# A change to a kernel

A Trainium2 kernel in Tile for eight cores. Each change is traced through the code before it is run; then its result is given, and at the end why.

## The inputs

From the reference program:

~~~python
kernel_name = 'mk_xattn_seq_d2_seqx_r4_04096b'
~~~

The reference program's inputs, by name, type and shape, before any split over the cores:

~~~text
x: bfloat16 [32, 112, 320]
ctx_2048: bfloat16 [32, 375, 512]
fside_S_0: bfloat16 [112]
L0_xattn_Wq: bfloat16 [320, 320]
L0_xattn_Wk: bfloat16 [320, 512]
L0_xattn_Wv: bfloat16 [320, 512]
L0_xattn_Wk_ip: bfloat16 [320, 512]
L0_xattn_Wv_ip: bfloat16 [320, 512]
L0_xattn_Wo: bfloat16 [320, 320]
L0_xattn_bo: bfloat16 [320]
L1_xattn_W_q: bfloat16 [320, 320]
L1_xattn_W_k: bfloat16 [512, 320]
L1_xattn_W_v: bfloat16 [512, 320]
L1_xattn_W_k_ip: bfloat16 [512, 320]
L1_xattn_W_v_ip: bfloat16 [512, 320]
L1_xattn_W_out: bfloat16 [320, 320]
L1_xattn_b_out: bfloat16 [320]
~~~

## The kernel

This version passes the check below. Parts that the changes do not touch are left out, as marked.

~~~python
import ml_dtypes
import numpy as np
from concourse import mybir
import concourse.bass as bass
F32 = mybir.dt.float32
BF = mybir.dt.bfloat16
AF = mybir.ActivationFunctionType
ALU = mybir.AluOpType
AX = mybir.AxisListType
I32 = mybir.dt.int32
SH = ("core_a", "core_b", "hbm")
NB, S, C, T, E, H = 4, 112, 320, 375, 512, 20
TXT0, TXT1 = 77, 371
KP = 400
OFF = (0, 128, 192)
ROWS0 = (128, 128, 119)
# ... lines 17 to 22 stand in the diff
def _tables():
    p = np.arange(128)
    k = p % 32
    ident = np.eye(128)
    bones = (p[:, None] // 16 == p[None, :] // 16)
    b4 = ((k >= 16) & (k < 20)) * 1.0
    def strip(cols):
        t = np.zeros((128, 72))
        for c, v in cols.items():
            t[:, c] = v
        return t
    mt = (p < 77) * 1.0
    ss = [strip({31: mt, 32: 1 - mt}), strip({32: 1.0}), strip({31: 1.0, 39: 1.0}), strip({31: 1.0}), strip({31: b4})]
# ... lines 36 to 38 left out
    s0 = sel(lambda r, c, g: r == 2 * g + c // 16)
    s1 = sel(lambda r, c, g: ((r == g) & (c < 16)) | ((r == 8 + g) & (c >= 16) & (c < 20)))
    s4 = sel(lambda r, c, g: (r == g) & (c >= 16) & (c < 20))
    tb = np.concatenate([bones, ident] + ss + [s0, s1, s4], 1).astype(np.float32).astype(ml_dtypes.bfloat16)
    mA = (p // 16 % 2 == 0) * 1.0
    fl = np.where((k >= 8) & (k < 13), 1e-12, 1.0)
    tf = np.stack([mA, 1 - mA, mt, 1 - mt, 0.25 * b4, b4, fl], 1)
    return np.ascontiguousarray(tb), np.ascontiguousarray(tf.astype(np.float32))
def kernel(tc, ins, outs):
# ... lines 48 to 55 left out
    def pool(name, bufs=1, psum=False):
# ... lines 57 to 62 left out
    wk = pool("wk", 2)
    vp = pool("vp", 2)
    pp = pool("pp", 16)
    kp0 = pool("kp0", 2)
    prp = pool("prp", 6)
    psc = pool("psc", 1, True)
    pacc = pool("pacc", 1, True)
    pgen = pool("pgen", 4, True)
    def ct(shape, dt, name):
        return cst.tile(shape, dt, name=name)
    tb = ct([128, tb_np.shape[1]], BF, "tb")
    tf = ct([128, tf_np.shape[1]], F32, "tf")
    bones, ident = tb[:, 0:128], tb[:, 128:256]
    def strip(i, first):
        o = 256 + 72 * i + 31 - first
        return tb[:, o:o + 32]
# ... lines 79 to 91 left out
    ctxT = ct([128, 4, 1536], BF, "ctxT")
# ... lines 93 to 99 left out
    e0, e1, e2, e3 = [pair_tile(f"e{i}") for i in range(4)]
# ... lines 101 to 105 left out
    xT = sqT("xT", xf, 448)
    WqT = sqT("WqT", ins["L0_xattn_Wq"], C)
    WviT = wT(e1[:, 0], ins["L0_xattn_Wv_ip"])
    WvT = wT(e1[:, 1], ins["L0_xattn_Wv"])
# ... lines 110 to 121 left out
    Wki1 = wload(e2[:, 0], ins["L1_xattn_W_k_ip"])
    Wk1 = wload(e2[:, 1], ins["L1_xattn_W_k"])
    Wv1 = wload(e3[:, 0], ins["L1_xattn_W_v"])
    Wvi1 = wload(e3[:, 1], ins["L1_xattn_W_v_ip"])
    Wq1 = ct([128, 3, C], BF, "Wq1")
    nc.sync.dma_start(out=Wq1[:, 0:2, :], in_=ins["L1_xattn_W_q"][0:256, :].rearrange("(k p) c -> p k c", p=128))
    nc.sync.dma_start(out=Wq1[:, 2, :], in_=ins["L1_xattn_W_q"][192:320, :])
    Wout = ct([128, 5, C], BF, "Wout")
# ... lines 130 to 134 left out
    bout = ct([1, C], BF, "bout")
    nc.sync.dma_start(out=bout[:], in_=ins["L1_xattn_b_out"][:].unsqueeze(0))
    mbc = ct([128, S], BF, "mbc")
    nc.sync.dma_start(out=mbc[:], in_=ins["fside_S_0"][:].unsqueeze(0).broadcast_to([128, S]))
    KT1 = ct([128, 3, NB, KP], BF, "KT1")
    nc.gpsimd.memset(KT1[:, :, :, T:KP], 0.0)
    V1 = ct([128, NB, 3, H, 32], BF, "V1")
    nc.gpsimd.memset(V1[:, :, :, :, 20:32], 0.0)
    U = ct([128, NB, 3, T + 1], BF, "U")
    xTb = ct([128, 3, 448], BF, "xTb")
    x1T = ct([128, 3, 448], BF, "x1T")
    WoT = ct([128, 5, C], BF, "WoT")
    q2 = [ct([128, 3, NB, 2, S], BF, f"q2_{l}") for l in range(2)]
    thr = [ct([128, NB, 3], F32, f"thr{l}") for l in range(2)]
    qmx = [ct([128, NB, 3], F32, f"qmx{l}") for l in range(2)]
    res = ct([S, NB, C], BF, "res")
    def gen():
        return pgen.tile([128, 512], F32, name="gen")
    cnt = [0]
    def evac(o, i, eng=None):
        if eng is None:
            cnt[0] += 1
            eng = "a" if cnt[0] % 2 else "v"
        if eng == "a":
            nc.scalar.activation(o, i, AF.Copy)
        else:
            nc.vector.tensor_copy(o, i)
    def kproj(dst, W, b, t0, t1, mc):
        g = gen()
        n = t1 - t0
        for kc in range(4):
            nc.tensor.matmul(g[:, 0:n], W[:, kc, OFF[mc]:OFF[mc] + 128], ctxT[:, kc, b * T + t0:b * T + t1],
                             start=kc == 0, stop=kc == 3)
        nc.vector.tensor_copy(dst[:, mc, t0:t1], g[:, 0:n])
    def kproj0(dst, b, mc):
        g = gen()
        for t0, t1, W in ((0, TXT0, WkT), (TXT0, T, WkiT)):
            for kc in range(4):
                nc.tensor.matmul(g[:, t0:t1], W[:, kc, OFF[mc]:OFF[mc] + 128], ctxT[:, kc, b * T + t0:b * T + t1],
                                 start=kc == 0, stop=kc == 3)
        nc.vector.tensor_copy(dst[:, mc, 0:T], g[:, 0:T])
    def vproj(W, b, tk):
        g = gen()
        for kc in range(4):
# ... lines 179 to 196 stand in the diff
                lo = 64 if kc == 2 else 0
                nc.tensor.matmul(g[:, mc * S:(mc + 1) * S], W[lo:128, kc, OFF[mc]:OFF[mc] + 128],
                                 src[lo:128, kc, b * S:(b + 1) * S], start=kc == 0, stop=kc == 2)
        gq = g[:, 0:3 * S]
        sq = wk.tile([128, 3 * S], BF, name="sq")
        nc.scalar.activation(sq[:], gq, AF.Square)
# ... lines 203 to 213 stand in the diff
    G_R = (0, 2, 0, 2, 2)
    GO = (0, 2, 1, 3, 4)
    class Scores:
        def __init__(self, l):
            self.l = l
        def pair(self, b, blks, K):
            ps = psc.tile([128, 2, 512], F32, name="ps")
            p = pp.tile([128, 2, 2, 224], BF, name="p")
            n = len(blks)
            for s, (g, tk) in enumerate(blks):
                mc, r0 = G_MC[g], G_R[g]
                for r in range(2):
                    lo = 32 * (r0 + r)
                    nc.tensor.matmul(ps[:, r, s * 224:(s + 1) * 224],
                                     K[lo:lo + 32, mc, tk * 128:(tk + 1) * 128],
                                     q2[self.l][lo:lo + 32, mc, b, :, :], start=True, stop=True)
            src = ps[:, :, 0:224 * n].rearrange("p r (s q) -> p s r q", s=n)
            if self.l:
                nc.scalar.activation(p[:, 0:n], src, AF.Exp, scale=0.25, bias=mC1[:])
            else:
                nc.scalar.activation(p[:, 0:n], src, AF.Exp, scale=0.25)
            return [(k, (p, s)) for s, k in enumerate(blks)]
    mC1 = ct([128, 1], F32, "mC1")
    nc.gpsimd.memset(mC1[:], -C1)
    def pv(acc, c0, blocks, rows, stat, first=None, **kw):
        for tk in range(3):
            p, s = blocks[tk]
            n = rows[tk]
            for j in range(4):
                st = tk == 0 if first is None else (first and tk == 0)
                nc.tensor.matmul(acc[32 * j:32 * j + 32, c0:c0 + S], stat(tk, j)[0:n],
                                 p[0:n, s, j // 2, (j % 2) * S:(j % 2 + 1) * S], start=st, stop=tk == 2,
                                 tile_position=(0, 32 * j), skip_group_check=first is not None)
    def spread(i, F, g, o):
# ... lines 248 to 260 stand in the diff
        t = wk.tile(shp, F32, name=name + "t")
        nc.vector.tensor_scalar(y[:].bitcast(I32), x.bitcast(I32), 1, None, ALU.arith_shift_right)
        nc.vector.tensor_scalar(y[:].bitcast(I32), y[:].bitcast(I32), -1, 0x5F3759DF, ALU.mult, ALU.add)
        for o in (y[:], out):
            nc.vector.scalar_tensor_tensor(t[:], x, -0.5, y[:], ALU.mult, ALU.mult)
            nc.vector.tensor_tensor(t[:], t[:], y[:], ALU.mult)
            nc.vector.scalar_tensor_tensor(o, t[:], 1.5, y[:], ALU.add, ALU.mult)
    wo_e = shr.tile([128, 3, H, 2, 16], BF, name="wo_e", tag="big")
    nc.gpsimd.memset(wo_n[64:128, 2, :], 0.0)
    for cc in range(3):
# ... lines 271 to 339 stand in the diff
            for cc in range(3):
                n = 64 if cc == 2 else 128
                nc.tensor.transpose(t[:, cc * 128:cc * 128 + n], wo_e[0:n, cc, 4 * g:4 * g + 4].rearrange("p h u d -> p (h u d)"),
                                    ident[0:n, 0:n])
            evac(WoT[:, g, :], t[:, 0:C])
# ... lines 345 to 350 stand in the diff
        nc.vector.tensor_tensor(sqS[:], ipc, ipc, ALU.mult)
        gn = gen()
        for kc in range(4):
            nc.tensor.matmul(gn[:, 0:16], ones128[:], sqS[:, kc].rearrange("p b t -> p (b t)"), start=kc == 0, stop=kc == 3)
        nm = wk.tile([128, 16], F32, name="nm")
        nc.vector.tensor_scalar(nm[:], gn[:, 0:16], 1e-24, None, ALU.max)
        nr = wk.tile([128, 16], F32, name="nr")
# ... lines 358 to 379 stand in the diff
            n = T - k * 128
            for kc in range(4):
                nc.tensor.matmul(g[:, 0:n], ctxT[:, kc, a:a + 128], ctxT[:, kc, a:a + n], start=kc == 0, stop=kc == 3)
            m = min(128, n)
            nc.vector.tensor_copy(U[:, b, k, k * 128:k * 128 + m], g[:, 0:m])
            if n > 128:
# ... lines 386 to 523 stand in the diff
    def flags():
        fl = wk.tile([128, 2, NB, 3], F32, name="fl")
        for l in range(2):
            nc.vector.tensor_tensor(fl[:, l], qmx[l][:], thr[l][:], ALU.is_gt)
        fr = wk.tile([128, 1], F32, name="fr")
        nc.vector.tensor_reduce(fr[:], fl[:].rearrange("p l b m -> p (l b m)"), AX.X, ALU.max)
        fb = wk.tile([128, 1], BF, name="fb")
        nc.vector.tensor_copy(fb[:], fr[:])
        g = gen()
        nc.tensor.matmul(g[0:1, 0:128], fb[:], ident, start=True, stop=True)
        nc.vector.tensor_reduce(fr[0:1], g[0:1, 0:128], AX.X, ALU.max)
        nc.vector.tensor_copy(myf[:], fr[0:1].broadcast_to([1, 16]))
    def flags_send():
        with tc.collective(replica_groups=[list(range(8))], shared_outs=[allf[:]], sems=1) as cc:
            (recv,) = cc.sems
            cc.remote_dma_broadcast_einops(allf[:], myf[:], remote_sem=recv, repeat="R p f -> S p R f")
            cc.wait_inc(recv, 16, acquire=[allf[:]])
# ... lines 541 to 571 stand in the diff
            (recv,) = cc.sems
            cc.remote_dma_broadcast_einops(every[b][:], src[:, b, :], remote_sem=recv, repeat="R p f -> S p R f")
            cc.wait_inc(recv, 16, acquire=[every[b][:]])
        nc.sync.dma_start(out=out[:, :, :].rearrange("(r b) s c -> b s r c", b=NB)[b], in_=every[b][:])
    flags_send()
    for b in range(NB):
        send(res, b)
    for cm in reversed(pools[2:]):
        cm.__exit__(None, None, None)
    flag = nc.values_load(flag_i[0:1, 0:1], min_val=0, max_val=1)
    with tc.If(flag > 0):
        exact_path(tc, ins, send, tb_d, tf_d)
    for cm in reversed(pools[:2]):
        cm.__exit__(None, None, None)
def exact_path(tc, ins, send, tb_d, tf_d):
    nc = tc.nc
    pools = []
    def pool(name, bufs=1, psum=False):
        cm = tc.psum_pool(name=name, bufs=bufs) if psum else tc.sbuf_pool(name=name, bufs=bufs)
        pools.append(cm)
        return cm.__enter__()
    cst = pool("x_cst")
    wk = pool("x_wk", 2)
    ps = pool("x_ps", 2, True)
    def ct(shape, name, dt=BF):
        return cst.tile(shape, dt, name="x_" + name)
    def wt(shape, name, dt=BF):
        return wk.tile(shape, dt, name="x_" + name)
    def bank(name="x_g", dt=F32):
        return ps.tile([128, 512], F32, name=name) if dt == F32 else ps.tile([128, 1024], BF, name=name)
    ident = ct([128, 128], "ident")
# ... lines 603 to 638 left out
    res = ct([S, NB, C], "res")
# ... lines 640 to 668 left out
        ob = wt([128, 1, C], "ob")
# ... lines 670 to 682 left out
        xT = transposed(wt([128, 3, S], "xT"), xn, S, C)
# ... lines 684 to 696 left out
        x1 = wt([128, 1, C], "x1")
        finish_layer(o[0:S, 0:C], W0["o"], bias[0], xn[0:S, 0, :], x1[0:S, 0, :])
        xT = transposed(wt([128, 3, S], "xT"), x1, S, C)
        V = natural(W1["v"], cT, 0, TXT1, "va")
# ... lines 701 to 703 left out
        sq = wt([S, E], "sq", F32)
# ... lines 705 to 751 left out
~~~

## The check

Each version is built for the chip and then run in the instruction-level simulator with its race detector on. The run must end, and the outputs must be finite and agree with the reference within bounds. A version can fail by a data race, a semaphore race, a deadlock, NaN or inf, wrong values, a read of memory that it has not written, or a refusal by the build. The simulator fills memory that was never written with NaN and refuses most reads of bytes that still belong to an earlier tile. Tile gives a tile its slot at its first write; tiles of one tag take their slots in the order in which the code first writes them, while other ready work may be reordered; a deadlock over slots is found when the kernel is built. The race detector takes semaphore waits and drains, with what follows from them, as order. Queue order serves between TensorE's matmuls and transposes, except in the row-tile case below; on another engine it does not order a compute instruction's write after an earlier compute instruction's read, whatever the distance. It also counts as data races, when nothing orders them, two engines on one PSUM bank and 32-partition quadrant, reads included; two matmuls from different row tiles of one tiling mode into one bank and quadrant; and two Pool instructions in which different Q7 cores both read or both write the same 16 partitions, the cores being counted from each operand's start partition. A wait on an engine's compute instruction covers its earlier compute instructions. Most reads of SBUF or PSUM bytes last written under another tensor's name are refused, padding included.

## Change 1, to the kernel above

~~~diff
--- before.py
+++ after.py
@@ -17,6 +17,11 @@
 ROWS1 = (128, 128, 115)
 LIM0 = (4.0 * 60.0) ** 2
 LIM1 = (4.0 * 37.0) ** 2
+RK0, RX, RV0, RWO, RL1 = 4000.0, 7000.0, 10000.0, 14000.0, 22000.0
+RC = (5000.0, 12000.0, 16000.0, 20000.0)
+DUE0 = (11000.0, 28000.0, 62000.0, 96000.0)
+DUE1 = (42000.0, 76000.0, 110000.0, 130000.0)
+SLACK = 60.0
 C1 = 6.0
 def input_shard_spec():
     return {"x": (SH, None, None), "ctx_2048": (SH, None, None)}
@@ -179,18 +184,19 @@
             a = b * T + tk * 128
             nc.tensor.matmul(g[:, 0:C], ctxT[:, kc, a:a + 128], W[:, kc, :], start=kc == 0, stop=kc == 3)
         return g[:, 0:C].rearrange("p (h d) -> p h d", h=H)
-    def limits(l, b, K):
+    def lim_a(l, b, K):
         m = wk.tile([128, 3], F32, name="mabs")
         nc.vector.tensor_reduce(m[:], K[:, :, 0:T], AX.X, ALU.max, apply_absolute_value=True)
         m2 = wk.tile([128, 4], BF, name="m2")
         nc.vector.tensor_tensor(m2[:, 0:3], m[:], m[:], ALU.mult)
+        return m2
+    def lim_b(l, b, m2):
         g = gen()
         nc.tensor.matmul(g[:, 0:3], bones, m2[:, 0:3], start=True, stop=True)
         r = thr[l][:, b, :]
         nc.vector.tensor_scalar(r, g[:, 0:3], (1.0 / LIM0, 1.0 / LIM1)[l], 1e-20, ALU.mult, ALU.add)
         nc.vector.reciprocal(r, r)
-        return r
-    def qproj(l, b, W, src, lim):
+    def q_a(l, b, W, src):
         g = gen()
         for mc in range(3):
             for kc in range(3):
@@ -203,11 +209,13 @@
         qs = wk.tile([128, 3, 2, S], BF, name="qs")
         for e in range(2):
             nc.scalar.activation(qs[:, :, e, :], gq.rearrange("p (m s) -> p m s", m=3), AF.Copy, scale=tf[:, e:e + 1])
+        return sq, qs
+    def q_b(l, b, sq, qs):
         qn = gen()
         nc.tensor.matmul(qn[:, 0:3 * S], bones, sq[:], start=True, stop=True)
         qv = qn[:, 0:3 * S].rearrange("p (m s) -> p m s", m=3)
         gt = wk.tile([128, 3, S], BF, name="gt")
-        nc.vector.tensor_tensor(gt[:], qv, lim.unsqueeze(2).broadcast_to([128, 3, S]), ALU.is_le)
+        nc.vector.tensor_tensor(gt[:], qv, thr[l][:, b, :].unsqueeze(2).broadcast_to([128, 3, S]), ALU.is_le)
         nc.vector.tensor_tensor(q2[l][:, :, b], qs[:], gt[:].unsqueeze(2).broadcast_to([128, 3, 2, S]), ALU.mult)
         nc.vector.tensor_reduce(qmx[l][:, b, :], qv, AX.X, ALU.max)
     G_MC = (0, 0, 1, 1, 2)
@@ -248,13 +256,12 @@
         for j in range(4):
             nc.tensor.matmul(o[32 * j:32 * j + 32], selm(i, g)[32 * j:32 * j + 32], F[32 * j:32 * j + 32, :],
                              start=True, stop=True, tile_position=(32 * j, 32 * j))
-    def spread_mul(i, F, dst, other, dt=None):
-        for g0, g1 in ((0, 4), (4, 5)):
-            n = (g1 - g0) * S
-            gx = gen()
-            for g in range(g0, g1):
-                spread(i, F, g, gx[:, (g - g0) * S:(g - g0 + 1) * S])
-            nc.vector.tensor_tensor(dst[:, g0:g1, :], gx[:, 0:n].rearrange("p (g s) -> p g s", s=S), other[:, g0:g1, :], ALU.mult)
+    def spread_mul(i, F, dst, other, g0, g1):
+        n = (g1 - g0) * S
+        gx = gen()
+        for g in range(g0, g1):
+            spread(i, F, g, gx[:, (g - g0) * S:(g - g0 + 1) * S])
+        nc.vector.tensor_tensor(dst[:, g0:g1, :], gx[:, 0:n].rearrange("p (g s) -> p g s", s=S), other[:, g0:g1, :], ALU.mult)
     def rsqrt(x, out, name):
         shp = list(x.shape)
         y = wk.tile(shp, F32, name=name + "y")
@@ -271,69 +278,101 @@
         nc.gpsimd.tensor_copy(wo_e[:, cc], wo_n[:, cc].rearrange("p (h d) -> p h d", h=H).unsqueeze(2).broadcast_to([128, H, 2, 16]))
     for i in range(3):
         nc.gpsimd.tensor_scalar(xTb[:, i, :], xT[:, i, :], bo[:, i:i + 1], None, ALU.add)
+    A_, D_, P_ = "act", "dve", "pool"
+    class Step:
+        def __init__(self, f, pe, posts, deps, due, gen=0, ps=0, take=(), give=()):
+            self.f, self.pe, self.posts, self.deps, self.due = f, pe, posts, list(deps), due
+            self.use = [("gen", gen), ("ps", ps)]
+            self.take, self.give = take, give
+            self.done = None
+    steps = []
+    def add(f, pe, posts=(), deps=(), due=0.0, **kw):
+        st = Step(f, pe, list(posts), deps, due, **kw)
+        steps.append(st)
+        return st
+    def at(t):
+        st = Step(None, 0, [], [], 0)
+        st.done = t
+        return st
     SEQ = [(0, 0), (0, 1), (0, 2), (2, 0), (2, 1), (2, 2), (1, 0), (1, 1), (1, 2), (3, 0), (3, 1), (3, 2),
            (4, 0), (4, 1), (4, 2)]
-    class L0:
-        def __init__(self, b):
-            self.b = b
-        def proj(self):
-            b = self.b
-            def k(mc):
-                if mc == 0:
-                    self.K = kp0.tile([128, 3, KP], BF, name="KT0")
-                    nc.gpsimd.memset(self.K[:, :, T:KP], 0.0)
-                kproj0(self.K, b, mc)
-            def q():
-                qproj(0, b, WqT, xT, limits(0, b, self.K))
-            def v(i):
-                if i == 0:
-                    self.V = vp.tile([128, 3, H, 32], BF, name="V0")
-                    nc.gpsimd.memset(self.V[:, 1:3, :, 0:16], 0.0)
-                    nc.vector.tensor_scalar(self.V[:, 0, :, 0:16], vproj(WvT, b, 0), tf[:, 2:3], None, ALU.mult)
-                elif i == 1:
-                    nc.scalar.activation(self.V[:, 0, :, 16:32], vproj(WviT, b, 0), AF.Copy, scale=tf[:, 3:4])
-                else:
-                    nc.scalar.activation(self.V[:, i - 1, :, 16:32], vproj(WviT, b, i - 1), AF.Copy)
-            return [lambda i=i: k(i) for i in range(3)] + [q] + [lambda i=i: v(i) for i in range(4)]
-        def steps(self):
-            b = self.b
-            d = {}
-            def s(i):
-                d.update(sc0.pair(b, SEQ[2 * i:2 * i + 2], self.K))
-            def v(i):
-                if i == 0:
-                    self.A = pacc.tile([128, 512], F32, name="accA")
-                    self.B = pacc.tile([128, 512], F32, name="accB")
-                    self.pvs = wk.tile([128, 5, S], BF, name="pvs")
-                g = GO[i]
-                blk = [d[g, tk] for tk in range(3)]
-                pv(self.B, S, blk, ROWS0, lambda tk, j: strip(0 if tk == 0 else 1, 2 * i), first=i == 0)
-                if i == 4:
-                    pv(self.B, 0, blk, ROWS0, lambda tk, j: self.V[:, tk, 4 * g + j, :], first=False)
-                else:
-                    pv(self.A, i * S, blk, ROWS0, lambda tk, j: self.V[:, tk, 4 * g + j, :])
-            def e1():
-                self.F = wk.tile([128, S], BF, name="F")
-                zc = wk.tile([128, S], F32, name="zc")
-                nc.vector.tensor_scalar(zc[:], self.B[:, S:2 * S], 1e-30, None, ALU.max)
-                nc.scalar.activation(self.pvs[:, 0:4, :], self.A[:, 0:4 * S].rearrange("p (g s) -> p g s", s=S), AF.Copy)
-                nc.scalar.activation(self.pvs[:, 4, :], self.B[:, 0:S], AF.Copy)
-                nc.vector.reciprocal(zc[:], zc[:])
-                nc.vector.tensor_copy(self.F[:], zc[:])
-            def e2():
-                self.o0 = wk.tile([128, 5, S], BF, name="o0")
-                spread_mul(0, self.F, self.o0, self.pvs)
-            def e3():
-                gx = gen()
-                for cc in range(3):
-                    for i in range(5):
-                        nc.tensor.matmul(gx[:, cc * S:(cc + 1) * S], WoT[:, GO[i], OFF[cc]:OFF[cc] + 128], self.o0[:, i, :],
-                                         start=i == 0, stop=i == 4)
-                nc.vector.tensor_tensor(x1T[:, :, b * S:(b + 1) * S], gx[:, 0:3 * S].rearrange("p (c s) -> p c s", c=3),
-                                        xTb[:, :, b * S:(b + 1) * S], ALU.add)
-            sl = [lambda i=i: s(i) for i in range(8)]
-            vl = [lambda i=i: v(i) for i in range(5)]
-            return sl, vl, [e1, e2, e3]
+    def score_of(i):
+        return sorted({k // 2 for k in range(3 * i, 3 * i + 3)})
+    RDY = {"k0": at(RK0), "x": at(RX), "v0": at(RV0), "wo": at(RWO), "l1": at(RL1), "ctx": [at(t) for t in RC]}
+    def proj0(b, due, st):
+        c = [RDY["ctx"][b]]
+        def k(mc):
+            if mc == 0:
+                st["K"] = kp0.tile([128, 3, KP], BF, name="KT0")
+                nc.gpsimd.memset(st["K"][:, :, T:KP], 0.0)
+            kproj0(st["K"], b, mc)
+        def v(i):
+            if i == 0:
+                st["V"] = vp.tile([128, 3, H, 32], BF, name="V0")
+                nc.gpsimd.memset(st["V"][:], 0.0)
+                nc.scalar.activation(st["V"][:, 0, :, 0:16], vproj(WvT, b, 0), AF.Copy, scale=tf[:, 2:3])
+            elif i == 1:
+                nc.scalar.activation(st["V"][:, 0, :, 16:32], vproj(WviT, b, 0), AF.Copy, scale=tf[:, 3:4])
+            else:
+                nc.scalar.activation(st["V"][:, i - 1, :, 16:32], vproj(WviT, b, i - 1), AF.Copy)
+        prev = []
+        ks = []
+        for mc in range(3):
+            ks.append(add(lambda mc=mc: k(mc), 780, [(D_, 480)], c + [RDY["k0"]] + ks[:1], due - 6000 + 100 * mc, gen=1, take=("kp0",) if mc == 0 else ()))
+        la = add(lambda: st.update(m2=lim_a(0, b, st["K"])), 0, [(D_, 1300), (D_, 150)], ks, due - 4500, take=("m2",))
+        lb = add(lambda: lim_b(0, b, st["m2"]), 60, [(D_, 130), (D_, 150)], [la], due - 2500, gen=1, give=("m2",))
+        qa = add(lambda: st.update(zip(("sq", "qs"), q_a(0, b, WqT, xT))), 550, [(A_, 340), (A_, 430), (A_, 430)], [RDY["x"]], due - 4600, gen=1, take=("sq",))
+        st["q"] = add(lambda: q_b(0, b, st["sq"], st["qs"]), 180, [(D_, 440), (D_, 440), (D_, 420)], [lb, qa], due - 2000, gen=1, give=("sq",))
+        st["k"] = ks
+        st["v"] = []
+        for i in range(4):
+            st["v"].append(add(lambda i=i: v(i), 660, [(A_, 420)], c + [RDY["v0"]] + st["v"][:1], due - 1500 + 1000 * i, gen=1, take=("vp",) if i == 0 else ()))
+    def att0(b, due, st, prev):
+        d = {}
+        q, V = st["q"], st["v"]
+        def s(i):
+            d.update(sc0.pair(b, SEQ[2 * i:2 * i + 2], st["K"]))
+        def v(i):
+            if i == 0:
+                st["A"] = pacc.tile([128, 512], F32, name="accA")
+                st["B"] = pacc.tile([128, 512], F32, name="accB")
+                st["pvs"] = wk.tile([128, 5, S], BF, name="pvs")
+            g = GO[i]
+            blk = [d[g, tk] for tk in range(3)]
+            pv(st["B"], S, blk, ROWS0, lambda tk, j: strip(0 if tk == 0 else 1, 2 * i), first=i == 0)
+            if i == 4:
+                pv(st["B"], 0, blk, ROWS0, lambda tk, j: st["V"][:, tk, 4 * g + j, :], first=False)
+            else:
+                pv(st["A"], i * S, blk, ROWS0, lambda tk, j: st["V"][:, tk, 4 * g + j, :])
+        def e1():
+            st["F"] = wk.tile([128, S], BF, name="F")
+            zc = wk.tile([128, S], F32, name="zc")
+            nc.vector.tensor_scalar(zc[:], st["B"][:, S:2 * S], 1e-30, None, ALU.max)
+            nc.scalar.activation(st["pvs"][:, 0:4, :], st["A"][:, 0:4 * S].rearrange("p (g s) -> p g s", s=S), AF.Copy)
+            nc.scalar.activation(st["pvs"][:, 4, :], st["B"][:, 0:S], AF.Copy)
+            nc.vector.reciprocal(zc[:], zc[:])
+            nc.vector.tensor_copy(st["F"][:], zc[:])
+            st["o0"] = wk.tile([128, 5, S], BF, name="o0")
+        def e3():
+            gx = gen()
+            for cc in range(3):
+                for i in range(5):
+                    nc.tensor.matmul(gx[:, cc * S:(cc + 1) * S], WoT[:, GO[i], OFF[cc]:OFF[cc] + 128], st["o0"][:, i, :],
+                                     start=i == 0, stop=i == 4)
+            nc.vector.tensor_tensor(x1T[:, :, b * S:(b + 1) * S], gx[:, 0:3 * S].rearrange("p (c s) -> p c s", c=3),
+                                    xTb[:, :, b * S:(b + 1) * S], ALU.add)
+        S_, V_ = [], []
+        for i in range(8):
+            S_.append(add(lambda i=i: s(i), 250, [(A_, 830 if i < 7 else 480)], [q], due + 1200 * i, ps=1, take=("pp",),
+                          give=("kp0",) if i == 7 else ()))
+        for i in range(5):
+            V_.append(add(lambda i=i: v(i), 380, [], [S_[k] for k in score_of(i)] + V + V_[-1:], due + 3600 * i * 0.667 + 3000,
+                          take=("acc",) if i == 0 else (), give=("vp",) + ("pp",) * 8 if i == 4 else ()))
+        e = due + 14000
+        f1 = add(e1, 0, [(A_, 430), (A_, 170), (D_, 200), (D_, 900), (D_, 250)], [V_[4]], e, give=("acc",), take=("ep0",))
+        f2 = [add(lambda g0=g0, g1=g1: spread_mul(0, st["F"], st["o0"], st["pvs"], g0, g1), 80 * (g1 - g0), [(D_, 130 * (g1 - g0))], [f1], e + 1500, gen=1)
+              for g0, g1 in ((0, 4), (4, 5))]
+        st["x1"] = add(e3, 950, [(D_, 450)], f2 + [wo_step], e + 2000, gen=1, give=("ep0",))
     def wo_prep():
         for g in range(5):
             t = pgen.tile([128, 1024], BF, name="gen")
@@ -345,6 +384,11 @@
     ctxS = ct([128, 4, NB, 4, 32], BF, "ctxS")
     Vip = ct([128, NB, C + 16], BF, "Vip")
     rn = ct([128, 2, NB * 4], F32, "rn")
+    ones128 = ct([128, 128], BF, "ones128")
+    nc.gpsimd.memset(ones128[:], 1.0)
+    one_row = ct([1, S], BF, "one_row")
+    nc.gpsimd.memset(one_row[:], 1.0)
+    sc0, sc1 = Scores(0), Scores(1)
     def rn_prep():
         sqS = wk.tile([128, 4, NB, 4], BF, name="sqS")
         ipc = ctxT[:, :, 0:1500].rearrange("p k (b t) -> p k b t", b=NB)[:, :, :, TXT1:T]
@@ -358,22 +402,27 @@
         rsqrt(nm[:], nr[:], "nm")
         for i in range(2):
             nc.vector.tensor_scalar(rn[:, i], nr[:], (0.25, 0.5)[i], None, ALU.mult)
-    def ip_prep():
+    def ctxS_prep():
         nc.gpsimd.memset(ctxS[:], 0.0)
         nc.gpsimd.memset(Vip[:, :, C:C + 16], 0.0)
         for kc in range(4):
             src = ctxT[:, kc, 0:1500].rearrange("p (b t) -> p b t", b=NB)[:, :, TXT1:T].unsqueeze(2).broadcast_to([128, NB, 4, 4])
             nc.gpsimd.tensor_copy(ctxS[:, kc, :, :, 16:20], src)
-        for b in range(NB):
-            g = gen()
+    def vip_prep(b):
+        g = gen()
+        for kc in range(4):
+            nc.tensor.matmul(g[:, 0:C], ctxS[:, kc, b].rearrange("p j c -> p (j c)"), Wvi1[:, kc, :], start=kc == 0, stop=kc == 3)
+        nc.scalar.activation(Vip[:, b, 0:C], g[:, 0:C], AF.Copy)
+    def kip_proj():
+        g = gen()
+        for mc in range(3):
             for kc in range(4):
-                nc.tensor.matmul(g[:, 0:C], ctxS[:, kc, b].rearrange("p j c -> p (j c)"), Wvi1[:, kc, :], start=kc == 0, stop=kc == 3)
-            evac(Vip[:, b, 0:C], g[:, 0:C])
-    def l1_proj(b):
-        def k(mc):
-            kproj(KT1[:, :, b], Wk1, b, 0, TXT1, mc)
-        def v(tk):
-            nc.scalar.activation(V1[:, b, tk, :, 0:16], vproj(Wv1, b, tk), AF.Copy)
+                nc.tensor.matmul(g[:, 16 * mc:16 * mc + 16], Wki1[:, kc, OFF[mc]:OFF[mc] + 128],
+                                 ctxT[:, kc, 0:1500].rearrange("p (b t) -> p b t", b=NB)[:, :, TXT1:T], start=kc == 0, stop=kc == 3)
+        for mc in range(3):
+            nc.vector.tensor_copy(KT1[:, mc, :, TXT1:T], g[:, 16 * mc:16 * mc + 16].rearrange("p (b t) -> p b t", b=NB))
+    def proj1(b, due, st, st0):
+        c = [RDY["ctx"][b], RDY["l1"]]
         def gram(k):
             g = gen()
             a = b * T + k * 128
@@ -386,138 +435,120 @@
                 nc.vector.tensor_scalar(U[:, b, k, (k + 1) * 128:T], g[:, 128:n], 2.0, None, ALU.mult)
             nc.gpsimd.tensor_tensor(V1[:, b, k, :, 16:20], U[:, b, k, TXT1:T].unsqueeze(1).broadcast_to([128, H, 4]),
                                     rn[:, 1 if k == 2 else 0, 4 * b:4 * b + 4].unsqueeze(1).broadcast_to([128, H, 4]), ALU.mult)
-        return [lambda i=i: k(i) for i in range(3)] + [lambda i=i: v(i) for i in range(3)] + [lambda i=i: gram(i) for i in range(3)]
-    def kip_proj():
-        for mc in range(3):
-            g = gen()
-            for kc in range(4):
-                nc.tensor.matmul(g[:, 0:16], Wki1[:, kc, OFF[mc]:OFF[mc] + 128],
-                                 ctxT[:, kc, 0:1500].rearrange("p (b t) -> p b t", b=NB)[:, :, TXT1:T], start=kc == 0, stop=kc == 3)
-            nc.vector.tensor_copy(KT1[:, mc, :, TXT1:T], g[:, 0:16].rearrange("p (b t) -> p b t", b=NB))
-    class L1:
-        def __init__(self, b):
-            self.b = b
-        def q(self):
-            qproj(1, self.b, Wq1, x1T, limits(1, self.b, KT1[:, :, self.b]))
-        def steps(self):
-            b = self.b
-            d = {}
-            st = self
-            def s(i):
-                d.update(sc1.pair(b, SEQ[2 * i:2 * i + 2], KT1[:, :, b]))
-            def v(i):
-                if i == 0:
-                    st.A = pacc.tile([128, 512], F32, name="accA")
-                    st.B = pacc.tile([128, 512], F32, name="accB")
-                    st.pvs = wk.tile([128, 5, S], BF, name="pvs")
-                g = GO[i]
-                blk = [d[g, tk] for tk in range(3)]
-                pv(st.B, S, blk, ROWS1, lambda tk, j: strip(2, i), first=i == 0)
-                if i == 4:
-                    pv(st.B, 0, blk, ROWS1, lambda tk, j: V1[:, b, tk, 4 * g + j, :], first=False)
-                else:
-                    pv(st.A, i * S, blk, ROWS1, lambda tk, j: V1[:, b, tk, 4 * g + j, :])
-            pr = {}
-            def u(i, m):
-                g = GO[i]
-                n = ROWS1[m]
-                up = gen()
-                for k in range(m + 1):
-                    p, sl = d[g, k]
-                    kn = ROWS1[k]
-                    nc.tensor.matmul(up[0:n, 0:448], U[0:kn, b, k, m * 128:m * 128 + n],
-                                     p[0:kn, sl].rearrange("p r q -> p (r q)"), start=k == 0, stop=k == m)
-                p, sl = d[g, m]
-                t = prp.tile([128, 1, 2, 224], BF, name="pr")
-                nc.vector.tensor_tensor(t[0:n, 0], up[0:n, 0:448].rearrange("p (r q) -> p r q", r=2), p[0:n, sl], ALU.mult)
-                pr[i, m] = (t, 0)
-            def n(i):
-                pv(st.B, 2 * S, [pr[i, m] for m in range(3)], ROWS1, lambda tk, j: strip(3, 8 + i), first=False)
-            def e1():
-                zz = wk.tile([128, S], F32, name="zz")
-                nc.scalar.activation(zz[:], st.B[:, S:2 * S], AF.Square, scale=tf[:, 6:7])
-                nc.vector.tensor_tensor(zz[:], st.B[:, 2 * S:3 * S], zz[:], ALU.max)
-                nc.scalar.activation(st.pvs[:, 0:4, :], st.A[:, 0:4 * S].rearrange("p (g s) -> p g s", s=S), AF.Copy)
-                nc.scalar.activation(st.pvs[:, 4, :], st.B[:, 0:S], AF.Copy)
-                st.F = wk.tile([128, S], BF, name="F")
-                rsqrt(zz[:], st.F[:], "zr")
-            def e2():
-                st.ob = wk.tile([128, 5, S], BF, name="ob")
-                spread_mul(1, st.F, st.ob, st.pvs)
-            def e3():
-                fu = wk.tile([128, 5, S], BF, name="fu")
-                for i0, i1 in ((0, 2), (2, 5)):
-                    gx = gen()
-                    for i in range(i0, i1):
-                        mc, r0 = G_MC[GO[i]], G_R[GO[i]]
-                        for j in range(4):
-                            lo = 32 * (r0 + j // 2)
-                            nc.tensor.matmul(gx[32 * j:32 * j + 32, (i - i0) * S:(i - i0 + 1) * S], KT1[lo:lo + 32, mc, b, TXT1 - 16:TXT1 + 16],
-                                             q2[1][lo:lo + 32, mc, b, j % 2, :], start=True, stop=True, tile_position=(lo, 32 * j))
-                    n = (i1 - i0) * S
-                    nc.vector.scalar_tensor_tensor(fu[:, i0:i1, :].rearrange("p g s -> p (g s)"), gx[:, 0:n], tf[:, 4:5],
-                                                   st.ob[:, i0:i1, :].rearrange("p g s -> p (g s)"), ALU.mult, ALU.add)
-                st.pe = wk.tile([128, 5, S], BF, name="pe")
-                nc.scalar.activation(st.pe[:], fu[:], AF.Exp, scale=tf[:, 5:6])
-            def e4():
-                z4 = gen()
-                for g in range(5):
-                    for j in range(4):
-                        nc.tensor.matmul(z4[32 * j:32 * j + 32, 0:S], strip(4, g)[32 * j:32 * j + 32], st.pe[32 * j:32 * j + 32, g, :],
-                                         start=g == 0, stop=g == 4, tile_position=(32 * j, 32 * j))
-                z4s = wk.tile([128, S], F32, name="z4s")
-                nc.vector.tensor_scalar(z4s[:], z4[:, 0:S], 1e-30, None, ALU.max)
-                nc.vector.reciprocal(z4s[:], z4s[:])
-                st.F4 = wk.tile([128, S], BF, name="F4")
-                nc.vector.tensor_tensor(st.F4[:], z4s[:], mbc[:], ALU.mult)
-            def e5():
-                st.pn = wk.tile([128, 5, S], BF, name="pn")
-                spread_mul(2, st.F4, st.pn, st.pe)
-                st.o1 = wk.tile([128, 5, S], BF, name="o1")
-                for g0, g1 in ((0, 4), (4, 5)):
-                    gi = gen()
-                    for g in range(g0, g1):
-                        for j in range(4):
-                            h = 4 * GO[g] + j
-                            nc.tensor.matmul(gi[32 * j:32 * j + 32, (g - g0) * S:(g - g0 + 1) * S], Vip[32 * j:32 * j + 32, b, 16 * h:16 * h + 32],
-                                             st.pn[32 * j:32 * j + 32, g, :], start=True, stop=True, tile_position=(32 * j, 32 * j))
-                    n = (g1 - g0) * S
-                    nc.vector.tensor_tensor(st.o1[:, g0:g1, :], gi[:, 0:n].rearrange("p (g s) -> p g s", s=S), st.ob[:, g0:g1, :], ALU.add)
-            def e6():
-                go = gen()
-                ov = go[0:S, 0:C]
-                for g in range(5):
-                    nc.tensor.matmul(ov, st.o1[:, g, :], Wout[:, GO[g], :], start=g == 0, stop=False, skip_group_check=True)
-                nc.tensor.matmul(ov, one_row[:], bout[:], start=False, stop=False, skip_group_check=True)
-                for kc in range(3):
-                    lo = 64 if kc == 2 else 0
-                    w = 64 if kc == 2 else 128
-                    nc.tensor.matmul(go[0:S, kc * 128:kc * 128 + w], x1T[lo:128, kc, b * S:(b + 1) * S], ident[lo:128, lo:128],
-                                     start=False, stop=kc == 2, skip_group_check=True)
-                nc.scalar.activation(res[:, b, :], ov, AF.Copy)
-            sl = [lambda i=i: s(i) for i in range(8)]
-            vl = [lambda i=i: v(i) for i in range(5)]
-            ul = [[lambda i=i, m=m: u(i, m) for m in range(3)] for i in range(5)]
-            nl = [lambda i=i: n(i) for i in range(5)]
-            return sl, vl, ul, nl, [e1, e2, e3, e4, e5, e6]
-    ones128 = ct([128, 128], BF, "ones128")
-    nc.gpsimd.memset(ones128[:], 1.0)
-    one_row = ct([1, S], BF, "one_row")
-    nc.gpsimd.memset(one_row[:], 1.0)
-    sc0, sc1 = Scores(0), Scores(1)
-    def merge(main, fill):
-        k = 0
-        for i, f in enumerate(main):
-            f()
-            while k < len(fill) and (k + 1) * len(main) <= (i + 1) * len(fill):
-                fill[k]()
-                k += 1
-        for f in fill[k:]:
-            f()
-    l0 = [L0(b) for b in range(NB)]
-    l1 = [L1(b) for b in range(NB)]
-    for f in l0[0].proj():
-        f()
+        ks = [add(lambda mc=mc: kproj(KT1[:, :, b], Wk1, b, 0, TXT1, mc), 770, [(D_, 480)], c, due - 9000 + 100 * mc, gen=1) for mc in range(3)]
+        la = add(lambda: st.update(m2=lim_a(1, b, KT1[:, :, b])), 0, [(D_, 1300), (D_, 150)], ks + [kip_step], due - 5500, take=("m2",))
+        lb = add(lambda: lim_b(1, b, st["m2"]), 60, [(D_, 130), (D_, 150)], [la], due - 4000, gen=1, give=("m2",))
+        qa = add(lambda: st.update(zip(("sq", "qs"), q_a(1, b, Wq1, x1T))), 550, [(A_, 340), (A_, 430), (A_, 430)], [st0["x1"], RDY["l1"]], due - 4600, gen=1, take=("sq",))
+        st["q"] = add(lambda: q_b(1, b, st["sq"], st["qs"]), 180, [(D_, 440), (D_, 440), (D_, 420)], [lb, qa], due - 2500, gen=1, give=("sq",))
+        st["v"] = [add(lambda i=i: nc.scalar.activation(V1[:, b, i, :, 0:16], vproj(Wv1, b, i), AF.Copy), 660, [(A_, 420)], c, due - 4000 + 300 * i, gen=1)
+                   for i in range(3)]
+        st["u"] = [add(lambda k=k: gram(k), 2.05 * (T - 128 * k), [(D_, 200), (D_, 330 - 130 * k), (P_, 400)], c + [rn_step], due - 3500 + 300 * k, gen=1)
+                   for k in range(3)]
+    def att1(b, due, st, last):
+        d = {}
+        pr = {}
+        def s(i):
+            d.update(sc1.pair(b, SEQ[2 * i:2 * i + 2], KT1[:, :, b]))
+        def v(i):
+            if i == 0:
+                st["A"] = pacc.tile([128, 512], F32, name="accA")
+                st["B"] = pacc.tile([128, 512], F32, name="accB")
+                st["pvs"] = wk.tile([128, 5, S], BF, name="pvs")
+            g = GO[i]
+            blk = [d[g, tk] for tk in range(3)]
+            pv(st["B"], S, blk, ROWS1, lambda tk, j: strip(2, i), first=i == 0)
+            if i == 4:
+                pv(st["B"], 0, blk, ROWS1, lambda tk, j: V1[:, b, tk, 4 * g + j, :], first=False)
+            else:
+                pv(st["A"], i * S, blk, ROWS1, lambda tk, j: V1[:, b, tk, 4 * g + j, :])
+        def u(i, m):
+            g = GO[i]
+            n = ROWS1[m]
+            up = gen()
+            for k in range(m + 1):
+                p, sl = d[g, k]
+                kn = ROWS1[k]
+                nc.tensor.matmul(up[0:n, 0:448], U[0:kn, b, k, m * 128:m * 128 + n],
+                                 p[0:kn, sl].rearrange("p r q -> p (r q)"), start=k == 0, stop=k == m)
+            p, sl = d[g, m]
+            t = prp.tile([128, 1, 2, 224], BF, name="pr")
+            nc.vector.tensor_tensor(t[0:n, 0], up[0:n, 0:448].rearrange("p (r q) -> p r q", r=2), p[0:n, sl], ALU.mult)
+            pr[i, m] = (t, 0)
+        def n(i):
+            pv(st["B"], 2 * S, [pr[i, m] for m in range(3)], ROWS1, lambda tk, j: strip(3, 8 + i), first=False)
+        def e1():
+            zz = wk.tile([128, S], F32, name="zz")
+            nc.scalar.activation(zz[:], st["B"][:, S:2 * S], AF.Square, scale=tf[:, 6:7])
+            nc.vector.tensor_tensor(zz[:], st["B"][:, 2 * S:3 * S], zz[:], ALU.max)
+            nc.scalar.activation(st["pvs"][:, 0:4, :], st["A"][:, 0:4 * S].rearrange("p (g s) -> p g s", s=S), AF.Copy)
+            nc.scalar.activation(st["pvs"][:, 4, :], st["B"][:, 0:S], AF.Copy)
+            st["F"] = wk.tile([128, S], BF, name="F")
+            rsqrt(zz[:], st["F"][:], "zr")
+            for nm in ("ob", "fu", "pe", "pn", "o1"):
+                st[nm] = wk.tile([128, 5, S], BF, name=nm)
+        def e3(i0, i1):
+            gx = gen()
+            for i in range(i0, i1):
+                mc, r0 = G_MC[GO[i]], G_R[GO[i]]
+                for j in range(4):
+                    lo = 32 * (r0 + j // 2)
+                    nc.tensor.matmul(gx[32 * j:32 * j + 32, (i - i0) * S:(i - i0 + 1) * S], KT1[lo:lo + 32, mc, b, TXT1 - 16:TXT1 + 16],
+                                     q2[1][lo:lo + 32, mc, b, j % 2, :], start=True, stop=True, tile_position=(lo, 32 * j))
+            w = (i1 - i0) * S
+            nc.vector.scalar_tensor_tensor(st["fu"][:, i0:i1, :].rearrange("p g s -> p (g s)"), gx[:, 0:w], tf[:, 4:5],
+                                           st["ob"][:, i0:i1, :].rearrange("p g s -> p (g s)"), ALU.mult, ALU.add)
+            nc.scalar.activation(st["pe"][:, i0:i1, :], st["fu"][:, i0:i1, :], AF.Exp, scale=tf[:, 5:6])
+        def e4():
+            z4 = gen()
+            for g in range(5):
+                for j in range(4):
+                    nc.tensor.matmul(z4[32 * j:32 * j + 32, 0:S], strip(4, g)[32 * j:32 * j + 32], st["pe"][32 * j:32 * j + 32, g, :],
+                                     start=g == 0, stop=g == 4, tile_position=(32 * j, 32 * j))
+            z4s = wk.tile([128, S], F32, name="z4s")
+            nc.vector.tensor_scalar(z4s[:], z4[:, 0:S], 1e-30, None, ALU.max)
+            nc.vector.reciprocal(z4s[:], z4s[:])
+            st["F4"] = wk.tile([128, S], BF, name="F4")
+            nc.vector.tensor_tensor(st["F4"][:], z4s[:], mbc[:], ALU.mult)
+        def e5(g0, g1):
+            gi = gen()
+            for g in range(g0, g1):
+                for j in range(4):
+                    h = 4 * GO[g] + j
+                    nc.tensor.matmul(gi[32 * j:32 * j + 32, (g - g0) * S:(g - g0 + 1) * S], Vip[32 * j:32 * j + 32, b, 16 * h:16 * h + 32],
+                                     st["pn"][32 * j:32 * j + 32, g, :], start=True, stop=True, tile_position=(32 * j, 32 * j))
+            w = (g1 - g0) * S
+            nc.vector.tensor_tensor(st["o1"][:, g0:g1, :], gi[:, 0:w].rearrange("p (g s) -> p g s", s=S), st["ob"][:, g0:g1, :], ALU.add)
+        def e6():
+            go = gen()
+            ov = go[0:S, 0:C]
+            nc.tensor.matmul(ov, one_row[:], bout[:], start=True, stop=False, skip_group_check=True)
+            for kc in range(3):
+                lo = 64 if kc == 2 else 0
+                w = 64 if kc == 2 else 128
+                nc.tensor.matmul(go[0:S, kc * 128:kc * 128 + w], x1T[lo:128, kc, b * S:(b + 1) * S], ident[lo:128, lo:128],
+                                 start=False, stop=False, skip_group_check=True)
+            for g in range(5):
+                nc.tensor.matmul(ov, st["o1"][:, g, :], Wout[:, GO[g], :], start=False, stop=g == 4, skip_group_check=True)
+            nc.scalar.activation(res[:, b, :], ov, AF.Copy)
+        S_, V_, N_ = [], [], []
+        for i in range(8):
+            S_.append(add(lambda i=i: s(i), 250, [(A_, 830 if i < 7 else 480)], [st["q"]], due + 1900 * i, ps=1, take=("pp",)))
+        for i in range(5):
+            sc = [S_[k] for k in score_of(i)]
+            V_.append(add(lambda i=i: v(i), 380, [], sc + st["v"] + st["u"] + V_[-1:], due + 3000 + 3200 * i, take=("acc",) if i == 0 else ()))
+            U_ = [add(lambda i=i, m=m: u(i, m), 235 * (m + 1), [(D_, 560)], sc + st["u"] + V_[i:], due + 3300 + 3200 * i + 500 * m, gen=1, take=("prp",)) for m in range(3)]
+            N_.append(add(lambda i=i: n(i), 200, [], U_ + N_[-1:], due + 6500 + 3200 * i, give=("prp",) * 3 + (("pp",) * 8 if i == 4 else ())))
+        e = due + 20000
+        f1 = add(e1, 0, [(A_, 200), (A_, 430), (A_, 170), (D_, 300)] + [(D_, 270)] * 8, [N_[4], V_[4]], e, give=("acc",), take=("ep1",))
+        G2 = ((0, 4), (4, 5))
+        f2 = [add(lambda g0=g0, g1=g1: spread_mul(1, st["F"], st["ob"], st["pvs"], g0, g1), 80 * (g1 - g0), [(D_, 130 * (g1 - g0))], [f1], e + 1000, gen=1)
+              for g0, g1 in G2]
+        f3 = [add(lambda i0=i0, i1=i1: e3(i0, i1), 90 * (i1 - i0), [(D_, 70 + 117 * (i1 - i0)), (A_, 190 + 95 * (i1 - i0))], f2, e + 2000, gen=1) for i0, i1 in ((0, 2), (2, 5))]
+        f4 = add(e4, 320, [(D_, 250), (D_, 900), (D_, 310)], f3, e + 3000, gen=1)
+        f5 = [add(lambda g0=g0, g1=g1: spread_mul(2, st["F4"], st["pn"], st["pe"], g0, g1), 80 * (g1 - g0), [(D_, 130 * (g1 - g0))], [f4], e + 4000, gen=1)
+              for g0, g1 in G2]
+        f6 = [add(lambda g0=g0, g1=g1: e5(g0, g1), 70 * (g1 - g0), [(D_, 130 * (g1 - g0))], f5, e + 5000, gen=1) for g0, g1 in G2]
+        st["out"] = add(e6, 1200, [(A_, 330)], f6, e + 6000, gen=1, give=("ep1",))
     flag_i = fix.tile([1, 1], mybir.dt.int32, name="flag_i")
     allf = fix.tile([1, 8, 16], BF, name="allf")
     myf = fix.tile([1, 16], BF, name="myf")
@@ -541,31 +572,66 @@
         fr = wk.tile([1, 1], F32, name="fs")
         nc.vector.tensor_reduce(fr[:], allf[:].rearrange("p r f -> p (r f)"), AX.X, ALU.max)
         nc.vector.tensor_copy(flag_i[:], fr[:])
-    fills = {
-        (0, 0): [wo_prep] + l0[1].proj() + [rn_prep],
-        (0, 1): [kip_proj] + l1_proj(0) + [l1[0].q, ip_prep],
-        (1, 0): l0[2].proj(),
-        (0, 2): l1_proj(1) + [l1[1].q],
-        (1, 1): l0[3].proj(),
-        (0, 3): l1_proj(2) + [l1[2].q],
-        (1, 2): l1_proj(3) + [l1[3].q, flags],
-        (1, 3): [],
-    }
-    tail = []
-    for l, b in ((0, 0), (0, 1), (1, 0), (0, 2), (1, 1), (0, 3), (1, 2), (1, 3)):
-        t = tail + [None] * (8 - len(tail))
-        if l == 0:
-            sl, vl, el = l0[b].steps()
-            main = [sl[0], sl[1], t[0], t[1], sl[2], t[2], vl[0], sl[3], t[3], vl[1], sl[4], t[4], sl[5], t[5], vl[2], sl[6], t[6], vl[3], sl[7]]
-            tail = [vl[4]] + el
-        else:
-            sl, vl, ul, nl, el = l1[b].steps()
-            main = [sl[0], sl[1], t[0], t[1], sl[2], t[2], vl[0]] + ul[0] + [t[3], sl[3], vl[1]] + ul[1] + [nl[0], t[4], sl[4], sl[5], vl[2]] + ul[2] + \
-                [nl[1], t[5], sl[6], vl[3]] + ul[3] + [nl[2], t[6], sl[7], vl[4]] + [nl[3]]
-            tail = [lambda u=ul[4] + [nl[4]]: [f() for f in u]] + el
-        merge([f for f in main if f], fills[l, b])
-    for f in tail:
-        f()
+    wo_step = add(wo_prep, 1100, [(A_, 400), (D_, 400)], [RDY["wo"]], DUE0[0] + 9000, gen=2)
+    rn_step = add(rn_prep, 60, [(D_, 2500)], [RDY["ctx"][3]], DUE1[0] - 9000, gen=1)
+    kip_step = add(kip_proj, 400, [(D_, 300)], [RDY["ctx"][3], RDY["l1"]], DUE1[0] - 9000, gen=1)
+    cs_step = add(ctxS_prep, 0, [(P_, 3000)], [RDY["ctx"][3]], DUE1[0] - 5000)
+    s0 = [{} for _ in range(NB)]
+    s1 = [{} for _ in range(NB)]
+    for b in range(NB):
+        proj0(b, DUE0[b], s0[b])
+        att0(b, DUE0[b], s0[b], None)
+    for b in range(NB):
+        vs = add(lambda b=b: vip_prep(b), 660, [(A_, 420)], [cs_step, RDY["l1"]], DUE1[b] + 8000, gen=1)
+        proj1(b, DUE1[b], s1[b], s0[b])
+        att1(b, DUE1[b], s1[b], b == NB - 1)
+        s1[b]["vip"] = vs
+    add(flags, 60, [(D_, 700)], [s0[b]["q"] for b in range(NB)] + [s1[b]["q"] for b in range(NB)], DUE1[3] + 9000, gen=1)
+    def plan(steps):
+        clk = {"pe": 0.0, A_: 0.0, D_: 0.0, P_: 0.0}
+        bank = {"gen": [0.0] * 4, "ps": [0.0]}
+        tok = {"acc": [0.0], "kp0": [0.0] * 2, "vp": [0.0] * 2, "prp": [0.0] * 6, "pp": [0.0] * 16, "sq": [0.0] * 2, "m2": [0.0] * 2, "ep0": [0.0], "ep1": [0.0]}
+        todo, order = list(steps), []
+        while todo:
+            best = None
+            for st in todo:
+                if any(x.done is None for x in st.deps):
+                    continue
+                need = {}
+                for t in st.take:
+                    need[t] = need.get(t, 0) + 1
+                if any(len(tok[t]) < k for t, k in need.items()):
+                    continue
+                r = max([clk["pe"] if st.pe else 0.0] + [x.done + 110 for x in st.deps] + [sorted(tok[t])[k - 1] for t, k in need.items()])
+                for k, n in st.use:
+                    if n:
+                        r = max(r, sorted(bank[k])[n - 1])
+                key = (max(r, clk["pe"] + SLACK), st.due)
+                if best is None or key < best[0]:
+                    best = (key, r, st)
+            assert best, "no step can run"
+            _, r, st = best
+            todo.remove(st)
+            order.append(st)
+            t = r + st.pe
+            if st.pe:
+                clk["pe"] = t
+            for t_ in st.take:
+                tok[t_].remove(min(tok[t_]))
+            for e, c in st.posts:
+                t = max(t + 110, clk[e]) + c
+                clk[e] = t
+            st.done = t
+            for k, n in st.use:
+                for _ in range(n):
+                    bank[k].remove(min(bank[k]))
+                    bank[k].append(t + 110)
+            for t_ in st.give:
+                tok[t_].append(t)
+        return order
+    with tc.manual_schedule(engines={mybir.EngineType.PE}):
+        for st in plan(steps):
+            st.f()
     every = [shr.tile([S, 8, C], BF, name=f"every{b}", tag=f"e{b}") for b in range(NB)]
     def send(src, b):
         with tc.collective(replica_groups=[list(range(8))], shared_outs=[every[b][:]], sems=1) as cc:
~~~

### Trace

1. Hunks in order.
 - Constants: planning times only (`RK0`, `RC`, `DUE0`, `DUE1`, `SLACK`).
 - `limits` splits into `lim_a`/`lim_b` (tags `mabs`, `m2`, one `gen` bank). `qproj` splits into `q_a`/`q_b` (tags `sq`, `qs`, `gt`, two `gen` banks).
 - `spread_mul` handles one range g0..g1 per call.
 - Classes `L0`/`L1` become `proj0`/`att0`/`proj1`/`att1`, which build `Step` objects. `V0` gets a full memset, and its first block goes to ScalarE.
 - `kip_proj` uses one bank instead of three. `ip_prep` splits into `ctxS_prep` and `vip_prep`. `ones128`, `one_row` and `Scores` move up.
 - L1 e3 runs exp per part. e6 starts with the bias matmul.
 - `merge` gives way to `plan`, with its order replayed under `tc.manual_schedule(engines={mybir.EngineType.PE})`.

2. Names at call time. `att0` reads `wo_step`, and `proj1` reads `kip_step` and `rn_step`; all are assigned before the loops that call them. `vip_prep`, `flags` and `myf` exist before the replay. Lambdas bind `i`, `m`, `g0`, `g1` by default arguments, and `st` is a function parameter. The `gen=0` parameter shadows `gen` only inside `Step.__init__`. Closed.

3. Score indices. `score_of(0)` covers keys 0..2, giving pairs {0,1}; `score_of(2)` covers 6..8, giving {3,4}; `score_of(4)` covers 12..14, giving {6,7}. SEQ lists groups 0,2,1,3,4, which is `GO`, so `d[g, tk]` is filled before each `v(i)`. Scores carry no chain, yet all eight of a batch have the same ready time and rising `due`, so s(0)..s(7) keep their order and `give=("kp0",)` on s(7) follows the last K read.

4. Banks. `psc` takes 2, `pacc` takes accA and accB, `pgen` takes 4: eight, as before. Each `gen` tile lives within one step. `wo_prep` rotates through five with `gen=2` planned; the real pool still has four, and each tile is evacuated inside its own iteration.

5. Can a slot wait depend on a later PE instruction? Tags against tokens: `p` has 16 slots, one per score, and eight return at V_[4] (layer 0) or N_[4] (layer 1). V is chained, and N_[4] follows U(4), N_[3] and, through U(4), V_[4], so no read of those eight tiles comes later. `pr` has 6 slots, three returned by each N_[i]; U(i) has a lower due than U(i+1). `KT0`, `V0`, `sq` and `m2` have two slots and two tokens each, with `qs` riding on `sq`.
 `pvs` seems to have three owners: accumulating, layer 0 epilogue, layer 1 epilogue. Its first write is in e1, however, after `ep0` or `ep1` is taken, so at most two are live in two slots. `F` counts the same. `o0`, `ob`, `fu`, `pe`, `pn` and `o1` have one live owner. Slots come from a free pool, so interleaved owners of `p` need no ring order.

6. Can the planner itself reach `assert best`? `q_a(0, b, ...)` waits only for x, so batches 2 and 3 may take both `sq` tokens early. Their `q_b` needs K(2) and K(3), freed by s(7) of batches 0 and 1, which already have q. Both finish, so no circle arises.
 For `pp`, batches 0 and 1 hold 8+8. V(0) follows its scores at once and returns eight. Later pairs such as att1(0) and att0(2) also sum to 16, whatever their interleave.
 A trap needs a third chain holding some `p`, while the owner of `acc` lacks tiles. Take att0(3) starting before att1(0) is ready: att0(2) then already has all its scores, so it is ready for a free `acc` first. Scores cost about 1.3 us each (250+110+830+110) and V only 0.38, so full chains drain quickly. The trap is not met on the estimated times, though a full replay was not made by hand.

7. Accumulators. In B, only `first=i == 0`, tk 0 starts. N_[0] depends on U(0), U on `V_[i:]`, which at that moment is V_[0]; thus the start precedes every column of the second statistic. V_[4] writes columns 0:S without start after the bits were cleared. The next batch's v(0) needs the `acc` token given by e1, and f1 waits on N_[4] and V_[4]. No foreign `first_mm` can clear the bits mid-group, the silent error the Trainium skill's PSUM page warns about.

8. Missing edge? `s1[b]["vip"] = vs` is stored, but f6 lists only f5. Does e5 get emitted before `vip_prep(b)` and read unwritten `Vip`? `cs_step` has due 37000, no PE time and no bank, and is ready at 20110; S of att1(0) has due 42000, so `cs_step` precedes it. The Pool estimate adds about 3 us. `vs(b)` then waits only for a bank, with due DUE1[b]+8000 against e5's DUE1[b]+25000. For b=0 that is 50000 against 67000, for b=3 138000 against 155000. Both use one `gen` bank, so e5 never has the smaller key while vs is ready, and vs is ready some twenty microseconds sooner. The write precedes the read in the trace, so Tile adds its semaphore. Closed by the `key` order rather than by an edge.

9. Other reads. V1 columns 16:20 come from gram after `rn_step`; V_ depends on `st["v"]` and `st["u"]`. KT1's IP columns come from `kip_step` before `lim_a`, hence before q and the scores. x1T precedes `q_a(1, ...)`. Layer 1's q_b guards q2 and qmx; `flags` waits on all eight. `pe` is complete before e4, as f4 depends on both f3 parts. K columns 375..399 are memset, and so is all of V0.

10. e6. `one_row` × `bout` with `start=True` writes [112, 320], four quadrants and every later column; identity and Wout matmuls then add, and the last Wout stops. The sum is unchanged. Row tiles: K=1 at row 0, K=128, then K=64 at row 64; these are different tiling modes, not two row tiles of one mode. The L1 e3 split (0,2),(2,5) keeps `G_R` 0,0 and then 2,2,2, so each output quadrant in a bank sees one row tile. Score pairs also never mix `G_R` 0 and 2.

11. kip_proj: three 16-column groups in one bank run one after another. A later start clears bits but not data, and the finished columns are then only read. The destination is [128, 4, 4] from 16 columns. Fits.

12. `V0` first block: ScalarE Copy with a [128,1] scale reads PSUM and writes bf16 in SBUF, legal. Tile orders the memset before it. Tile shapes and tags do not grow, so no space question arises. `manual_schedule` fixes the PE order to the trace order, in which each producer comes first; its internals are not printed.

13. Weighing: no certain fault is found. The riskiest access is `Vip` in e5 without an edge, closed by `key = (max(r, clk["pe"] + SLACK), st.due)` with vs due 17000 earlier. The remaining doubt is a planner or slot standstill over `pp` and `acc`. The forecast is a pass.

Verdict before the run: it passes the check (chance of passing: 77 in 100).

### Result

The version passed the check.

## Why change 1 passed

A near version deadlocked:

~~~text
concourse.bass_interp.DeadlockException: Deadlock detected!
Tile KT0_1733 (needed by I-1734, InstMemset from kernel.py::307) is waiting for a slot of tag 'KT0' (without tag= or offset=, a tile's tag is its name) of pool 'kp0' (bufs=2); all of that tag's slots are held by KT0_331, KT0_921.
Tile V0_1771 (needed by I-1772, InstMemset from kernel.py::312) is waiting for a slot of tag 'V0' (without tag= or offset=, a tile's tag is its name) of pool 'vp' (bufs=2); all of that tag's slots are held by V0_1034, V0_485.
[cut]
~~~

From that version to this one:

~~~diff
--- before.py
+++ after.py
@@ -320,8 +320,8 @@
         for mc in range(3):
             ks.append(add(lambda mc=mc: k(mc), 780, [(D_, 480)], c + [RDY["k0"]] + ks[:1], due - 6000 + 100 * mc, gen=1, take=("kp0",) if mc == 0 else ()))
-        la = add(lambda: st.update(m2=lim_a(0, b, st["K"])), 0, [(D_, 1300), (D_, 150)], ks, due - 4500)
-        lb = add(lambda: lim_b(0, b, st["m2"]), 60, [(D_, 130), (D_, 150)], [la], due - 2500, gen=1)
-        qa = add(lambda: st.update(zip(("sq", "qs"), q_a(0, b, WqT, xT))), 550, [(A_, 340), (A_, 430), (A_, 430)], [RDY["x"]], due - 4600, gen=1)
-        st["q"] = add(lambda: q_b(0, b, st["sq"], st["qs"]), 180, [(D_, 440), (D_, 440), (D_, 420)], [lb, qa], due - 2000, gen=1)
+        la = add(lambda: st.update(m2=lim_a(0, b, st["K"])), 0, [(D_, 1300), (D_, 150)], ks, due - 4500, take=("m2",))
+        lb = add(lambda: lim_b(0, b, st["m2"]), 60, [(D_, 130), (D_, 150)], [la], due - 2500, gen=1, give=("m2",))
+        qa = add(lambda: st.update(zip(("sq", "qs"), q_a(0, b, WqT, xT))), 550, [(A_, 340), (A_, 430), (A_, 430)], [RDY["x"]], due - 4600, gen=1, take=("sq",))
+        st["q"] = add(lambda: q_b(0, b, st["sq"], st["qs"]), 180, [(D_, 440), (D_, 440), (D_, 420)], [lb, qa], due - 2000, gen=1, give=("sq",))
         st["k"] = ks
         st["v"] = []
@@ -370,8 +370,8 @@
                           take=("acc",) if i == 0 else (), give=("vp",) + ("pp",) * 8 if i == 4 else ()))
         e = due + 14000
-        f1 = add(e1, 0, [(A_, 430), (A_, 170), (D_, 200), (D_, 900), (D_, 250)], [V_[4]], e, give=("acc",))
+        f1 = add(e1, 0, [(A_, 430), (A_, 170), (D_, 200), (D_, 900), (D_, 250)], [V_[4]], e, give=("acc",), take=("ep0",))
         f2 = [add(lambda g0=g0, g1=g1: spread_mul(0, st["F"], st["o0"], st["pvs"], g0, g1), 80 * (g1 - g0), [(D_, 130 * (g1 - g0))], [f1], e + 1500, gen=1)
               for g0, g1 in ((0, 4), (4, 5))]
-        st["x1"] = add(e3, 950, [(D_, 450)], f2 + [wo_step], e + 2000, gen=1)
+        st["x1"] = add(e3, 950, [(D_, 450)], f2 + [wo_step], e + 2000, gen=1, give=("ep0",))
     def wo_prep():
         for g in range(5):
@@ -437,8 +437,8 @@
                                     rn[:, 1 if k == 2 else 0, 4 * b:4 * b + 4].unsqueeze(1).broadcast_to([128, H, 4]), ALU.mult)
         ks = [add(lambda mc=mc: kproj(KT1[:, :, b], Wk1, b, 0, TXT1, mc), 770, [(D_, 480)], c, due - 9000 + 100 * mc, gen=1) for mc in range(3)]
-        la = add(lambda: st.update(m2=lim_a(1, b, KT1[:, :, b])), 0, [(D_, 1300), (D_, 150)], ks + [kip_step], due - 5500)
-        lb = add(lambda: lim_b(1, b, st["m2"]), 60, [(D_, 130), (D_, 150)], [la], due - 4000, gen=1)
-        qa = add(lambda: st.update(zip(("sq", "qs"), q_a(1, b, Wq1, x1T))), 550, [(A_, 340), (A_, 430), (A_, 430)], [st0["x1"], RDY["l1"]], due - 4600, gen=1)
-        st["q"] = add(lambda: q_b(1, b, st["sq"], st["qs"]), 180, [(D_, 440), (D_, 440), (D_, 420)], [lb, qa], due - 2500, gen=1)
+        la = add(lambda: st.update(m2=lim_a(1, b, KT1[:, :, b])), 0, [(D_, 1300), (D_, 150)], ks + [kip_step], due - 5500, take=("m2",))
+        lb = add(lambda: lim_b(1, b, st["m2"]), 60, [(D_, 130), (D_, 150)], [la], due - 4000, gen=1, give=("m2",))
+        qa = add(lambda: st.update(zip(("sq", "qs"), q_a(1, b, Wq1, x1T))), 550, [(A_, 340), (A_, 430), (A_, 430)], [st0["x1"], RDY["l1"]], due - 4600, gen=1, take=("sq",))
+        st["q"] = add(lambda: q_b(1, b, st["sq"], st["qs"]), 180, [(D_, 440), (D_, 440), (D_, 420)], [lb, qa], due - 2500, gen=1, give=("sq",))
         st["v"] = [add(lambda i=i: nc.scalar.activation(V1[:, b, i, :, 0:16], vproj(Wv1, b, i), AF.Copy), 660, [(A_, 420)], c, due - 4000 + 300 * i, gen=1)
                    for i in range(3)]
@@ -540,5 +540,5 @@
             N_.append(add(lambda i=i: n(i), 200, [], U_ + N_[-1:], due + 6500 + 3200 * i, give=("prp",) * 3 + (("pp",) * 8 if i == 4 else ())))
         e = due + 20000
-        f1 = add(e1, 0, [(A_, 200), (A_, 430), (A_, 170), (D_, 300)] + [(D_, 270)] * 8, [N_[4], V_[4]], e, give=("acc",))
+        f1 = add(e1, 0, [(A_, 200), (A_, 430), (A_, 170), (D_, 300)] + [(D_, 270)] * 8, [N_[4], V_[4]], e, give=("acc",), take=("ep1",))
         G2 = ((0, 4), (4, 5))
         f2 = [add(lambda g0=g0, g1=g1: spread_mul(1, st["F"], st["ob"], st["pvs"], g0, g1), 80 * (g1 - g0), [(D_, 130 * (g1 - g0))], [f1], e + 1000, gen=1)
@@ -549,5 +549,5 @@
               for g0, g1 in G2]
         f6 = [add(lambda g0=g0, g1=g1: e5(g0, g1), 70 * (g1 - g0), [(D_, 130 * (g1 - g0))], f5, e + 5000, gen=1) for g0, g1 in G2]
-        st["out"] = add(e6, 1200, [(A_, 330)], f6, e + 6000, gen=1)
+        st["out"] = add(e6, 1200, [(A_, 330)], f6, e + 6000, gen=1, give=("ep1",))
     flag_i = fix.tile([1, 1], mybir.dt.int32, name="flag_i")
     allf = fix.tile([1, 8, 16], BF, name="allf")
@@ -591,5 +591,5 @@
         clk = {"pe": 0.0, A_: 0.0, D_: 0.0, P_: 0.0}
         bank = {"gen": [0.0] * 4, "ps": [0.0]}
-        tok = {"acc": [0.0], "kp0": [0.0] * 2, "vp": [0.0] * 2, "prp": [0.0] * 6, "pp": [0.0] * 16}
+        tok = {"acc": [0.0], "kp0": [0.0] * 2, "vp": [0.0] * 2, "prp": [0.0] * 6, "pp": [0.0] * 16, "sq": [0.0] * 2, "m2": [0.0] * 2, "ep0": [0.0], "ep1": [0.0]}
         todo, order = list(steps), []
         while todo:
~~~

The riskiest property is that the PE order is fixed: `plan` picks it and `tc.manual_schedule` replays it. If a PE instruction that waits for a slot, itself or through what it depends on, stands ahead of the PE step that frees that slot, nothing reorders the two.

The `wk` pool has `bufs=2`. `q_a` writes `sq` and `qs`, which only `q_b` reads later, and layer 0's `q_a` waits on nothing but `RDY["x"]`. In the passing version a third `q_a` needs `take=("sq",)`, and only `q_b` gives that token back. `m2` is counted the same way from `lim_a` to `lim_b`. `ep0` and `ep1` allow one epilogue per layer at a time, so at most two owners share `pvs` and `F`. `tok` holds two `sq`, two `m2`, one `ep0` and one `ep1`.

The near version lacks exactly these tokens and deadlocks. Its message shows `KT0_1733` and `V0_1771` waiting, yet `kp0` and `vp` were already counted there. Those waits are therefore likely the far end of the circle: PE work that would free `KT0_331` and `V0_485` stands behind a step stalled over an uncounted `wk` tag. The message is cut, so which tag closed it is not shown.

The rule comes from the check's text and the message: a tile takes its slot at its first write, and the build finds slot deadlocks. The near version gives no program.

On a chip. No chip run of this version is shown, and a pass in the simulator leaves that open.

The trace in hindsight. Step 5 decided it: it matched `sq`, `m2`, `ep0` and `ep1` against the slots, the very tokens the near version lacks. Step 6 rested partly on a guess, "The trap is not met on the estimated times", with no full replay; the result settles that no planner assertion or slot standstill occurs. Step 8's "some twenty microseconds sooner" is also an estimate. Recounted, `cs_step` starts no earlier than 20110, ends no earlier than 23220, and `vip_prep` is ready from 23330, past the 22110 of `RDY["l1"]`; the dues 50000 against 67000 and 138000 against 155000 stand. Step 12 left the internals of `manual_schedule` open. The pass settles these for this build and simulator only.

To carry over. When a planner fixes one engine's order over tiles with few slots, count a token for every tag whose tile lives from one step to a later one, work-pool tags included, and check that each token returns only at the last reader.
